# A change to a kernel

A Trainium2 kernel in raw Bass. Each change is traced through the code before it is run; then its result is given, and at the end why.

## The inputs

From the reference program:

~~~python
kernel_name = 'mk_flamingo_gated_d2_seqx_r8_9c915e'
~~~

The reference program's inputs, by name, type and shape:

~~~text
x: float32 [16, 64, 512]
ctx_4096: float32 [16, 64, 512]
mask_BxSxS2_ff1: float32 [16, 64, 64]
g_xattn: float32 [2]
g_ffn: float32 [2]
L0_xattn_Wq: float32 [64, 64]
L0_xattn_bq: float32 [64]
L0_xattn_Wk: float32 [64, 64]
L0_xattn_bk: float32 [64]
L0_xattn_Wv: float32 [64, 64]
L0_xattn_bv: float32 [64]
L0_xattn_Wo: float32 [64, 64]
L0_xattn_bo: float32 [64]
L0_ffn_gate: float32 [8, 16]
L0_ffn_kernel: float32 [512, 512]
L0_ffn_bias: float32 [512]
L0_ffn_lora_A: float32 [16, 32, 512]
L0_ffn_lora_B: float32 [16, 512, 32]
L0_ffn_lora_A_shared: float32 [32, 512]
L0_ffn_lora_B_shared: float32 [512, 32]
L1_xattn_wq: float32 [512, 4096]
L1_xattn_wk: float32 [512, 1024]
L1_xattn_wv: float32 [512, 1024]
L1_xattn_wo: float32 [4096, 512]
L1_ffn_router_w: float32 [4, 512]
L1_ffn_A: float32 [4, 16, 512]
L1_ffn_B: float32 [4, 512, 16]
~~~

## The kernel

This version passes the check below. Parts that the changes do not touch are left out, as marked.

~~~python
from contextlib import ExitStack
import numpy as np
import concourse.bass as bass
from concourse import mybir
F32 = mybir.dt.float32
F32R = mybir.dt.float32r
ALU = mybir.AluOpType
ACT = mybir.ActivationFunctionType
AX_X = mybir.AxisListType.X
P = 128
BATCH, SEQ, D = 16, 64, 512
PAIRS = BATCH * SEQ // P
# ... lines 13 to 20 left out
HALF = P // RANK
GROUPS, GH, DK = 8, 4, 128
MASKED = -1e9
HUGE = 3e38
EXPERTS, ERANK = 4, 16
MID = EXPERTS * ERANK
LORA_SCALE = 4.0
ds = bass.ds
def after(eng, sem, value):
    if not isinstance(value, int) or value > 0:
        eng.wait_ge(sem, value)
def three_passes(pe, out, weights, moving, k_steps, part=None):
    last = None
    for k in part or range(k_steps):
        wh, wl = weights(k)
        mh, ml = moving(k)
        for n, (w, m) in enumerate(((wl, mh), (wh, ml), (wh, mh))):
            last = pe.matmul(out, w, m, start=(k == 0 and n == 0), stop=(k == k_steps - 1 and n == 2))
    return last
class Pool:
    def __init__(self, nc, ctx, stage):
        self.nc, self.ctx, self.stage = nc, ctx, stage
    def sb(self, name, shape, dt=F32):
        return self.ctx.enter_context(self.nc.sbuf_tensor(f"{self.stage}_{name}", shape, dt))
    def ps(self, name, shape):
        return self.ctx.enter_context(self.nc.psum_tensor(f"{self.stage}_{name}", shape, F32))
    def sem(self, name):
        return self.ctx.enter_context(self.nc.semaphore(f"{self.stage}_{name}"))
class RowNorm:
# ... lines 50 to 55 left out
    def moments_of(self, dve, src, turn):
# ... lines 57 to 64 left out
        dve.tensor_scalar(self.moments[:, 1:2], self.moments[:, 1:2], EPS, None, ALU.add).then_inc(self.steps, 1)
# ... lines 66 to 71 left out
    def apply(self, dve, out, src, turn):
        dve.wait_ge(self.rooted, turn + 2)
        dve.tensor_scalar(out, src, self.moments[:, 0:1], self.rstd[:], ALU.subtract, ALU.mult)\
# ... lines 75 to 77 left out
def layer_0_attention(nc, a, x_all, ident, gates, k_dram, v_dram, ffn):
    with ExitStack() as ctx:
        al = Pool(nc, ctx, "a")
# ... lines 81 to 89 left out
        cosk, sink = al.sb("cosk", [P, SEQ]), al.sb("sink", [P, SEQ])
# ... lines 91 to 94 left out
        DEPTH = 6
# ... lines 96 to 113 left out
        q_ps, k_ps = al.ps("q_ps", [P, D]), al.ps("k_ps", [P, D])
        s_ps = al.ps("s_ps", [P, 2, D])
        e_ps = [al.ps("e_ps0", [P, D]), al.ps("e_ps1", [P, D])]
        e_ps = [s_ps[:, 0], s_ps[:, 1], e_ps[0][:], e_ps[1][:]]
        kv_ps = [al.ps("kv_ps0", [P, D]), al.ps("kv_ps1", [P, D])]
# ... lines 119 to 132 left out
        def ctx_low(eng, chunks, done):
            for k in chunks:
                eng.wait_ge(s["ctx_hi"], k + 1)
                eng.tensor_tensor(ctxTl[:, k], big[:, k], ctxTh[:, k].bitcast(F32), ALU.subtract).then_inc(done, 1)
# ... lines 137 to 183 left out
        def _(act):
# ... lines 185 to 192 left out
            def split_wk(g):
                act.wait_ge(s["wk_in"], 16 * g + 16)
                after(act, s["k1"], g)
                act.activation(wh[:], land[:], ACT.Copy).then_inc(s["whi"], 1)
            def take_tile(p):
                after(act, s["v1"], p)
                cols = ds(p * P, P)
                act.activation(tokh[:], ctxTh[:, :, cols].bitcast(F32), ACT.Copy)
                act.activation(tokl[:], ctxTl[:, :, cols].bitcast(F32), ACT.Copy).then_inc(s["tok"], 1)
# ... lines 202 to 209 left out
            def swap_k(p, h):
                act.wait_ge(s["kcos"], 2 * p + h + 1)
                after(act, s["kready"], 2 * p)
                act.activation(ksw[0:64, h], kv_ps[1 - h][64:128, :], ACT.Copy).then_inc(s["ksw"], 1)
                act.activation(ksw[64:128, h], kv_ps[1 - h][0:64, :], ACT.Copy).then_inc(s["ksw"], 1)
# ... lines 215 to 218 left out
            def high_part(p, i):
                act.wait_ge(s["prod"], WIN * p + halved[i] + 1)
                after(act, s["score"], WIN * p + (score_order.index(halved[i - 2]) + 1 if i >= 2 else 0))
                act.activation(prodh[:, i % 2], prod[:, halved[i] % DEPTH], ACT.Copy).then_inc(s["prod_hi"], 1)
            def body(p, more=True, before=True):
# ... lines 224 to 228 left out
                for h in range(2):
# ... lines 230 to 234 left out
                    act.activation(sT[:, h], s_ps[:, h], ACT.Copy).then_inc(s["sT_ev"], 1)
# ... lines 236 to 244 left out
                act.activation(vrow[:, 0], kv_ps[1][:], ACT.Copy).then_inc(s["v0_ev"], 1)
                act.wait_ge(s["norm"], p + 1)
                for w in range(WIN):
                    after(act, s["e"], WIN * p + max(w - 3, 0))
                    act.activation(rep[:, w % 4].rearrange("p t (h c) -> p t h c", c=HD0),
                                   probs[:, :, w, :].rearrange("p t (h o) -> p t h o", o=1)
                                   .broadcast_to([P, 4, ROWS0, HD0]), ACT.Copy).then_inc(s["rep"], 1)
                    if w == 2 and more:
                        k_evacuate(p + 1)
                    if w == 11:
                        act.wait_ge(s["v1"], p + 1)
                        act.activation(vrow[:, 1], kv_ps[0][:], ACT.Copy).then_inc(s["v1_ev"], 1)
# ... lines 257 to 259 left out
            for k in range(KT):
                act.wait_ge(ctxT_in[k], 16)
                act.activation(ctxTh[:, k], big[:, k], ACT.Copy).then_inc(s["ctx_hi"], 1)
# ... lines 263 to 266 left out
            act.activation(pick_r[:], pick[:], ACT.Copy).then_inc(s["pick_r"], 1)
# ... lines 268 to 274 left out
            act.activation(gbo[:], bias[:, 3:4], ACT.Copy, scale=gates[:, 0:1]).then_inc(s["gate"], 1)
            act.wait_ge(s["gate"], 2)
            v_evacuate(0)
            for k in range(KT):
                act.wait_ge(wv_in[k], 16)
                act.activation(wvh[:, k], big[:, k], ACT.Copy).then_inc(s["wv_hi"], 1)
# ... lines 281 to 290 left out
        def _(pool):
# ... lines 292 to 296 left out
            def split_wk(g):
                pool.wait_ge(s["whi"], g + 1)
                after(pool, s["k1"], g)
                pool.tensor_tensor(wl[:], land[:], wh[:].bitcast(F32), ALU.subtract).then_inc(s["wlo"], 1)
            def rotate_k(p, h):
# ... lines 302 to 304 left out
                kv = ksw[:, h].rearrange("p (b q) -> p b q", q=SEQ)
                pool.tensor_tensor(kv, kv, sink[:].rearrange("p (o q) -> p o q", o=1)
                                   .broadcast_to([P, D // SEQ, SEQ]), ALU.mult).then_inc(s["kt2"], 1)
                pool.wait_ge(s["kt2"], 2 * p + h + 1)
                pool.wait_ge(s["kcos"], 2 * p + h + 1)
                pool.tensor_tensor(krot[:, h], krot[:, h], ksw[:, h], ALU.add).then_inc(s["kready"], 1)
            def x_update(p):
                pool.wait_ge(s["o_ev"], p + 1)
                xp = tile_of(x_all, p)
                pool.tensor_tensor(xp, xp, otmp[:], ALU.add).then_inc(s["x_add"], 1)
            def sum_two(p, j):
                pool.wait_ge(s["ev"], WIN * p + 2 * j + 2)
                after(pool, s["quad"], QUADS * p + max(j // 2 - 1, 0))
                pool.tensor_tensor(evs[:, j % 4], ev[:, 2 * j % 4], ev[:, (2 * j + 1) % 4], ALU.add)\
                    .then_inc(s["pair"], 1)
            def low_part(p, i):
                pool.wait_ge(s["prod_hi"], len(halved) * (p - 1) + i + 1)
                pool.tensor_tensor(prodl[:, i % 2], prod[:, halved[i] % DEPTH], prodh[:, i % 2].bitcast(F32), ALU.subtract)\
# ... lines 323 to 342 left out
            for k in range(KT):
                pool.wait_ge(s["wv_hi"], k + 1)
                pool.tensor_tensor(wvl[:, k], big[:, k], wvh[:, k].bitcast(F32), ALU.subtract).then_inc(s["wv_lo"], 1)
# ... lines 346 to 351 left out
        def _(dve):
            def k_cos(p, h):
                dve.wait_ge(s[f"k{h}"], p + 1)
                after(dve, s["k_st"], 16 * p)
                dve.tensor_tensor(krot[:, h].rearrange("p (b q) -> p b q", q=SEQ),
                                  kv_ps[1 - h][:].rearrange("p (b q) -> p b q", q=SEQ),
                                  cosk[:].rearrange("p (o q) -> p o q", o=1).broadcast_to([P, D // SEQ, SEQ]),
# ... lines 359 to 364 left out
            def sum_four(p, m):
                dve.wait_ge(s["pair"], 8 * p + 2 * m + 2)
                after(dve, s["osum"], QUADS * p + max(m - 1, 0))
                dve.tensor_tensor(evq[:, m % 2], evs[:, 2 * m % 4], evs[:, (2 * m + 1) % 4], ALU.add)\
                   .then_inc(s["quad"], 1)
            def body(p, more=True, before=True):
                dve.wait_ge(s["l0q"], p + 1)
                dve.wait_ge(s["k_ev"], p + 1)
                for w in range(WIN):
# ... lines 374 to 379 left out
                    dve.scalar_tensor_tensor(prod[:, w % DEPTH], q_ps[:], bias[:, 0:1], kpad[:, w:w + D],
                                             ALU.add, ALU.mult).then_inc(s["prod"], 1)
# ... lines 382 to 402 left out
                dve.tensor_tensor(probs[:], scores, by_row(smax), ALU.subtract).then_inc(s["sub"], 1)
                k_cos(p, 1)
                dve.wait_ge(s["expd"], p + 1)
                dve.tensor_reduce(ssum[:], probs[:].rearrange("p t w r -> p t r w"), AX_X, ALU.add).then_inc(s["ssum"], 1)
# ... lines 407 to 428 left out
        def _(pe):
# ... lines 430 to 446 left out
            def body(p, more=True, before=True):
# ... lines 448 to 453 left out
                for n, w in enumerate(score_order if before else range(WIN)):
                    c = (7 - w % 8) * ROWS0
                    start, stop = n % 8 == 0, n % 8 == 7
                    if w in halved and before:
# ... lines 458 to 460 left out
                        last = pe.matmul(s_ps[:, w // 8], pick_r[:, c:c + P], prodh[:, i % 2], start=False, stop=stop)
                    else:
                        pe.wait_ge(s["prod"], WIN * p + w + 1)
                        last = pe.matmul(s_ps[:, w // 8], pick[:, c:c + P], prod[:, w % DEPTH], start=start, stop=stop)
                    last.then_inc(s["score"], 1)
# ... lines 466 to 477 left out
                for t in range(4):
                    for h in range(2):
                        c = (2 * (t % 2) + h) * P
                        last = pe.transpose(s_ps[:, t // 2, c:c + P], sT[:, h, t * P:t * P + P], ident[:])
                last.then_inc(s["sc"], 1)
# ... lines 483 to 495 left out
                for w in range(WIN):
                    pe.wait_ge(s["rep"], WIN * p + w + 1)
                    after(pe, s["ev"], WIN * p + max(w - 3, 0))
                    for t in range(4):
                        last = pe.transpose(e_ps[w % 4][:, t * P:t * P + P], rep[:, w % 4, t], ident[:])
                    last.then_inc(s["e"], 1)
                    if w in (2, 5, 8):
                        k = (w + 1) // 3
                        last = v_proj(1, [k])
                        if k == KT - 1:
                            last.then_inc(s["v1"], 1)
# ... lines 507 to 529 left out
class FfnInputs:
# ... lines 531 to 547 left out
    def effective_a(self, pe, bank, k):
# ... lines 549 to 551 left out
        for c in range(LORA_CHUNKS):
            last = pe.matmul(bank, self.lora_a[:, c, k * P:k * P + P], self.mix[:, c].rearrange("p b r -> p (b r)"),
                             start=(c == 0), stop=(c == LORA_CHUNKS - 1))
        last.then_inc(self.a, 1)
    def keep_a(self, act, bank, k):
        act.wait_ge(self.a, k + 1)
        act.activation(self.a_all[:, k, :, 0:RANK], bank.rearrange("p (b r) -> p b r", r=RANK), ACT.Copy)\
# ... lines 559 to 566 left out
def layer_0_ffn(nc, a, x_all, ident, gates, xTh, xTl, ffn, att):
    with ExitStack() as ctx:
        al = Pool(nc, ctx, "f")
# ... lines 570 to 578 left out
        t1_ps = al.ps("t1_ps", [P, KT, P])
        ax_ps = al.ps("ax_ps", [P, 2 * RANK])
        axT_ps = al.ps("axT_ps", [2 * RANK, P])
        out_ps = al.ps("out_ps", [P, 2, D])
        t2_ps = al.ps("t2_ps", [P, KT, P])
# ... lines 584 to 616 left out
        def _(act):
            def transposed(p):
                act.wait_ge(s["t1"], p + 1)
                after(act, s["base"], p)
                act.activation(xnT[:], t1_ps[:], ACT.Copy).then_inc(s["t1_ev"], 1)
            def middle(p):
                act.wait_ge(s["ax"], p + 1)
                after(act, s["axT"], p)
                act.activation(ax[:], ax_ps[:], ACT.Copy).then_inc(s["ax_ev"], 1)
                act.wait_ge(s["axT"], p + 1)
                after(act, s["out"], p)
                act.activation(axT[0:2 * RANK, :], axT_ps[:], ACT.Copy).then_inc(s["axT_ev"], 1)
            def high(p):
                act.wait_ge(s["t2"], p + 1)
                act.activation(xTh[:, :, ds(p * P, P)], t2_ps[:], ACT.Copy).then_inc(s["hi"], 1)
            for h in range(2):
                act.wait_ge(s["eff"], h + 1)
                for q in range(HALF):
                    act.activation(b_all[0:RANK, h * HALF + q], out_ps[q * RANK:q * RANK + RANK, h], ACT.Copy)\
# ... lines 636 to 649 left out
        def _(dve):
# ... lines 651 to 653 left out
            def update(p, more=True):
                xp = tile_of(x_all, p)
                dve.wait_ge(s["out"], p + 1)
                dve.scalar_tensor_tensor(xp, tile_of(out_ps, p % 2), gates[:, 2:3], xp, ALU.mult, ALU.add).then_inc(s["x2"], 1)
# ... lines 658 to 663 left out
            def low(p):
                dve.wait_ge(s["hi"], p + 1)
                cols = ds(p * P, P)
                dve.tensor_tensor(xTl[:, :, cols], t2_ps[:], xTh[:, :, cols].bitcast(F32), ALU.subtract)\
# ... lines 668 to 682 left out
        def _(pe):
            def effective_b(h):
                for c in range(LORA_CHUNKS):
                    last = pe.matmul(out_ps[:, h], mix[:, c, h * HALF:h * HALF + HALF].rearrange("p b r -> p (b r)"),
                                     lora_b[:, c], start=(c == 0), stop=(c == LORA_CHUNKS - 1))
                last.then_inc(s["eff"], 1)
            def transpose(p):
                pe.wait_ge(norm1.applied, p + 1)
                after(pe, s["t1_ev"], p)
                for k in range(KT):
                    last = pe.transpose(t1_ps[:, k], xn[:, k * P:k * P + P], ident[:])
                last.then_inc(s["t1"], 1)
            def base(p):
                pe.wait_ge(s["t1_ev"], p + 1)
                after(pe, s["ax_ev"], p)
                for k in range(KT):
                    last = pe.matmul(ax_ps[:], xnT[:, k], a_all[:, k, ds(p, 1), :].rearrange("p o r -> p (o r)"),
                                     start=(k == 0), stop=(k == KT - 1))
                last.then_inc(s["ax"], 1)
                if not isinstance(p, int) or p >= 2:
                    pe.wait_ge(s["x2"], p - 1)
                for k in range(KT):
# ... lines 705 to 707 left out
                    last = pe.matmul(tile_of(out_ps, p % 2), xnT[:, k], kern[:, k], start=(k == 0), stop=False)
                    if k == 2:
                        pe.transpose(axT_ps[:], ax[:], ident[:]).then_inc(s["axT"], 1)
                last.then_inc(s["base"], 1)
            def again(p):
                pe.wait_ge(norm2.applied, p + 1)
                after(pe, s["lo"], p)
                for k in range(KT):
                    last = pe.transpose(t2_ps[:, k], xn2[:, k * P:k * P + P], ident[:])
                last.then_inc(s["t2"], 1)
# ... lines 718 to 750 left out
class Experts:
# ... lines 752 to 768 left out
    def b_high(self, act):
        act.wait_ge(self.loaded, 16 * self.LOADS)
        act.activation(self.bh[:], self.b[:], ACT.Copy).then_inc(self.b_hi, 1)
    def b_low(self, pool):
        pool.wait_ge(self.b_hi, 1)
        pool.tensor_tensor(self.bl[:], self.b[:], self.bh[:].bitcast(F32), ALU.subtract).then_inc(self.b_lo, 1)
# ... lines 775 to 780 left out
    def transpose(self, pe, ident, t_ps, t):
        if 0 <= t < PAIRS:
            pe.wait_ge(self.norm.applied, t + 1)
            after(pe, self.t_ev, t)
            for k in range(KT):
                last = pe.transpose(t_ps[:, k], self.xn[:, t % 2, k * P:k * P + P], ident[:])
            last.then_inc(self.t, 1)
    def copy(self, act, t_ps, t):
        act.wait_ge(self.t, t + 1)
        after(act, self.m, t - 1)
        act.activation(self.xnT[:, t % 2], t_ps[:], ACT.Copy).then_inc(self.t_ev, 1)
    def logits(self, pe, m_ps, t):
        if t == 0:
            pe.wait_ge(self.loaded, 16 * self.LOADS)
        if 0 <= t < PAIRS:
            pe.wait_ge(self.t_ev, t + 1)
            after(pe, self.m_ev, t)
            for k in range(KT):
                last = pe.matmul(m_ps[:], self.xnT[:, t % 2, k], self.router_a[:, k], start=(k == 0), stop=(k == KT - 1))
            last.then_inc(self.m, 1)
    def keep(self, dve, m_ps, t):
        if t >= 0:
            dve.wait_ge(self.m, t + 1)
            dve.tensor_copy(self.mid[:, t], m_ps[:]).then_inc(self.m_ev, 1)
class AttentionInputs:
    def __init__(self, al, k_dram, v_dram):
        self.cosq, self.sinq = al.sb("cosq", [P, SEQ]), al.sb("sinq", [P, SEQ])
        self.cap = al.sb("cap", [P, PAIRS, 2, SEQ])
        self.wq_land = al.sb("wq_land", [P, KT, GH * DK])
        self.wqh, self.wql = al.sb("wqh", [P, KT, GH * DK], F32R), al.sb("wql", [P, KT, GH * DK], F32R)
        self.wo_land = al.sb("wo_land", [P, GH, D])
        self.kT = al.sb("kT", [P, PAIRS * P])
        self.vr = al.sb("vr", [P, PAIRS, DK])
        self.s = {n: al.sem(n) for n in ("tab_in", "mask_in", "wq_in", "wo_in", "k_in", "v_in", "wq_hi", "wq_lo", "q")}
        self.a_ps = [al.ps("a_ps0", [P, D]), al.ps("a_ps1", [P, D])]
        self.k_dram, self.v_dram = k_dram, v_dram
    def load_wq(self, sp, a, g):
        sp.dma_start(self.wq_land[:], a["wq"].rearrange("(k p) n -> p k n", p=P)[:, :, ds(g * (GH * DK), GH * DK)])\
          .then_inc(self.s["wq_in"], 16)
    def load_wo(self, sp, a, g):
        sp.dma_start(self.wo_land[:], a["wo"].rearrange("(h p) n -> p h n", p=P)[:, ds(g * GH, GH), :])\
# ... lines 822 to 824 left out
    def load_v(self, sp, g):
        sp.dma_start(self.vr[:], self.v_dram[ds(g, 1)].rearrange("o p t n -> p (o t) n")).then_inc(self.s["v_in"], 16)
    def load_first(self, sp, a):
        self.load_wq(sp, a, 0)
        sp.dma_start(self.cosq[:], a["cosq"]).then_inc(self.s["tab_in"], 16)
        sp.dma_start(self.sinq[:], a["sinq"]).then_inc(self.s["tab_in"], 16)
        for h in (0, 64):
            sp.dma_start(self.cap[h:h + 64].rearrange("p t b k -> p (t b) k"), a["mask"].rearrange("b q k -> q b k"))\
              .then_inc(self.s["mask_in"], 16)
        self.load_k(sp, 0)
        self.load_wo(sp, a, 0)
        self.load_v(sp, 0)
        sp.wait_ge(self.s["wq_lo"], KT)
        self.load_wq(sp, a, 1)
    def q_tile(self, pe, bank, i, xTh, xTl):
        h, half = i % GH, i // GH
        three_passes(pe, bank, lambda k: (self.wqh[:, k, h * DK:h * DK + DK], self.wql[:, k, h * DK:h * DK + DK]),
                     lambda k: (xTh[:, k, half * D:half * D + D], xTl[:, k, half * D:half * D + D]), KT)\
            .then_inc(self.s["q"], 1)
    def wq_high(self, act, g):
        act.wait_ge(self.s["wq_in"], 16 * g + 16)
        for k in range(KT):
            act.activation(self.wqh[:, k], self.wq_land[:, k], ACT.Copy).then_inc(self.s["wq_hi"], 1)
    def wq_low(self, pool, g, part=None):
        for k in part or range(KT):
            pool.wait_ge(self.s["wq_hi"], KT * g + k + 1)
            pool.tensor_tensor(self.wql[:, k], self.wq_land[:, k], self.wqh[:, k].bitcast(F32), ALU.subtract)\
                .then_inc(self.s["wq_lo"], 1)
def layer_1_attention(nc, a, x_all, gates, ident, xTh, xTl, att, experts):
    with ExitStack() as ctx:
        al = Pool(nc, ctx, "g")
        cosq, sinq, cap, wqh, wql = att.cosq, att.sinq, att.cap, att.wqh, att.wql
        wo_land, kT, vr = att.wo_land, att.kT, att.vr
        woh, wol = al.sb("woh", [P, GH, D], F32R), al.sb("wol", [P, GH, D], F32R)
        qT = al.sb("qT", [P, BATCH, GH, SEQ])
        qcos, qsw = al.sb("qcos", [P, 2, D]), al.sb("qsw", [P, 2, D])
        S = al.sb("S", [P, PAIRS, 2, P])
        smax, ssum, srec = (al.sb(n, [P, PAIRS, 4]) for n in ("smax", "ssum", "srec"))
        PT = al.sb("PT", [P, PAIRS, 2 * P])
# ... lines 864 to 870 stand in the diff
            "t", "pt", "av", "ohi", "olo", "wo", "x")}
        s.update(att.s)
        xt_ps, m_ps = al.ps("xt_ps", [P, KT, P]), al.ps("m_ps", [P, MID + EXPERTS])
        QT = 2 * GH
        CH = 4
# ... lines 876 to 883 stand in the diff
        def late(g):
            return not isinstance(g, int) or g > 0
        per_seq = "p (b q) -> p b q"
        block = ctx.enter_context(nc.Block())
        @block.sync
        def _(sp):
            experts.load(sp, a)
            def group(g, wq=True):
                if wq:
                    sp.wait_ge(s["wq_lo"], KT * g + 2 * KT)
                    att.load_wq(sp, a, g + 2)
                sp.wait_ge(s["score"], CH * g + CH)
                att.load_k(sp, g + 1)
                sp.wait_ge(s["wo_lo"], GH * g + GH)
                att.load_wo(sp, a, g + 1)
                sp.wait_ge(s["av"], PAIRS * g + PAIRS)
                att.load_v(sp, g + 1)
            group(0)
            with sp.Fori(1, GROUPS - 2) as g:
                group(g)
            group(GROUPS - 2, wq=False)
        @block.scalar
        def _(act):
            def swap(g, i, first=False):
                n = QT * g + i
                act.wait_ge(s["q"], n + 1)
                if not first or i >= 2:
                    act.wait_ge(s["qrot"], n - 1)
                for h in (0, 64):
                    act.activation(qsw[h:h + 64, i % 2], bank("q", i, first)[64 - h:128 - h, :], ACT.Copy)\
                       .then_inc(s["qsw"], 1)
            def wo_high(g, high):
                act.wait_ge(s["wo_in"], 16 * g + 16)
                for h in range(GH):
                    act.activation(high[:, h], wo_land[:, h], ACT.Copy).then_inc(s["wo_hi"], 1)
            def exp(g, c):
                act.wait_ge(s["sub"], CH * g + c + 1)
                t = S[:, 2 * c:2 * c + 2]
                act.activation(t, t, ACT.Exp).then_inc(s["expd"], 1)
            def group(g, q=True, wq=True):
                def out_high(t):
# ... lines 925 to 931 stand in the diff
                exp(g, 0)
                exp(g, 1)
                exp(g, 2)
                if q and late(g):
                    act.wait_ge(s["wo"], PAIRS * g)
                    wo_high(g, woh)
                if not q:
                    transposed(0)
                    transposed(1)
                    out_high(0)
                if late(g):
                    exp(g, 3)
                for i in range(AHEAD):
                    if i == 1 and not late(g):
                        exp(g, 3)
                    if i == AHEAD - 1 and q:
                        transposed(0)
                        transposed(1)
                    if q:
# ... lines 951 to 970 stand in the diff
                        experts.copy(act, xt_ps, t)
            for i in range(QT):
                swap(0, i, first=True)
            act.wait_ge(s["q"], QT)
            att.wq_high(act, 1)
            group(0)
            experts.b_high(act)
            with act.Fori(1, GROUPS - 2) as g:
                group(g)
            group(GROUPS - 2, wq=False)
            group(GROUPS - 1, q=False, wq=False)
        @block.gpsimd
        def _(pool):
            def sine(g, i):
                n = QT * g + i
                pool.wait_ge(s["qsw"], 2 * n + 2)
                t = qsw[:, i % 2].rearrange(per_seq, q=SEQ)
                pool.tensor_tensor(t, t, sinq[:].rearrange("p (o q) -> p o q", o=1).broadcast_to([P, D // SEQ, SEQ]),
                                   ALU.mult).then_inc(s["qsin"], 1)
            def wo_low(g, high, low):
                for h in range(GH):
                    pool.wait_ge(s["wo_hi"], GH * g + h + 1)
                    pool.tensor_tensor(low[:, h], wo_land[:, h], high[:, h].bitcast(F32), ALU.subtract)\
                        .then_inc(s["wo_lo"], 1)
            def group(g, q=True, wq=True):
                if q:
                    if late(g):
                        wo_low(g, woh, wol)
                    for i in range(QT):
                        sine(g + 1, i)
                        if i == AHEAD - 1 and not late(g):
                            wo_low(g, woh, wol)
                    if wq:
                        att.wq_low(pool, g + 2)
                    else:
                        wo_low(g + 1, wqh, wql)
            pool.wait_ge(s["tab_in"], 32)
            for i in range(QT):
# ... lines 1009 to 1011 left out
            experts.b_low(pool)
# ... lines 1013 to 1016 left out
            experts.norm.start(pool)
            for t in range(PAIRS):
                experts.norm.root(pool, t)
        @block.vector
        def _(dve):
# ... lines 1022 to 1026 left out
            dve.tensor_scalar(flat, flat, MASKED, None, ALU.add).then_inc(s["cap0"], 1)
            dve.wait_ge(s["cap0"], 2)
            def cosine(g, i, first=False):
                n = QT * g + i
                dve.wait_ge(s["qsw"], 2 * n + 2)
                dve.tensor_tensor(qcos[:, i % 2].rearrange(per_seq, q=SEQ),
                                  bank("q", i, first)[:].rearrange(per_seq, q=SEQ),
                                  cosq[:].rearrange("p (o q) -> p o q", o=1).broadcast_to([P, D // SEQ, SEQ]),
                                  ALU.mult).then_inc(s["qcos"], 1)
            def rotate(g, i):
                n = QT * g + i
                if i == 0:
                    after(dve, s["score"], CH * g)
                dve.wait_ge(s["qcos"], n + 1)
                dve.wait_ge(s["qsin"], n + 1)
                h, half = i % GH, i // GH
                dve.tensor_tensor(qT[:, half * 8:half * 8 + 8, h, :], qcos[:, i % 2].rearrange(per_seq, q=SEQ),
                                  qsw[:, i % 2].rearrange(per_seq, q=SEQ), ALU.add).then_inc(s["qrot"], 1)
            def rows(t, c):
                return t[:, 2 * c:2 * c + 2].rearrange("p t n -> p (t n)").rearrange("p (n o) -> p n o", o=1)\
                    .broadcast_to([P, 8, SEQ])
            def chunk(c):
                return S[:, 2 * c:2 * c + 2].rearrange("p t h n -> p (t h n)").rearrange("p (n k) -> p n k", k=SEQ)
            def stat(t, c):
                return t[:, 2 * c:2 * c + 2].rearrange("p t n -> p (t n)")
            def group(g, q=True):
                def limit(c):
                    dve.wait_ge(s["score"], CH * g + c + 1)
                    for t in range(2):
                        last = dve.tensor_tensor(
                            S[:, 2 * c + t], s_ps[c % 2][:, t * 2 * P:(t + 1) * 2 * P].rearrange("p (h n) -> p h n", h=2),
                            cap[:, 2 * c + t].rearrange("p b k -> p (b k)").rearrange("p (o n) -> p o n", o=1)
                            .broadcast_to([P, 2, P]), ALU.min)
                    last.then_inc(s["cap"], 1)
                def less_max(c):
                    dve.wait_ge(s["cap"], CH * g + c + 1)
                    dve.tensor_reduce(stat(smax, c), chunk(c), AX_X, ALU.max).then_inc(s["mx"], 1)
                    dve.wait_ge(s["mx"], CH * g + c + 1)
                    dve.tensor_tensor(chunk(c), chunk(c), rows(smax, c), ALU.subtract).then_inc(s["sub"], 1)
                def normalise(c):
                    dve.wait_ge(s["expd"], CH * g + c + 1)
                    dve.tensor_reduce(stat(ssum, c), chunk(c), AX_X, ALU.add).then_inc(s["ssum"], 1)
                    dve.wait_ge(s["ssum"], CH * g + c + 1)
                    dve.reciprocal(stat(srec, c), stat(ssum, c)).then_inc(s["srec"], 1)
                    dve.wait_ge(s["srec"], CH * g + c + 1)
                    dve.tensor_tensor(chunk(c), chunk(c), rows(srec, c), ALU.mult).then_inc(s["norm"], 1)
# ... lines 1073 to 1080 stand in the diff
                    dve.scalar_tensor_tensor(x_all[:, t], bank("out", t)[:], gates[:, 1:2], x_all[:, t],
                                             ALU.mult, ALU.add).then_inc(s["x"], 1)
                after(dve, s["t"], PAIRS * g)
                limit(0)
                limit(1)
                less_max(0)
                limit(2)
                less_max(1)
                limit(3)
                normalise(0)
                less_max(2)
                if late(g):
                    add(g - 1, PAIRS - 2)
                normalise(1)
                if late(g):
                    add(g - 1, PAIRS - 1)
                if not q:
                    out_low(0)
                if not late(g):
                    cosine(g + 1, 0)
                less_max(3)
                normalise(2)
                if not q:
                    out_low(1)
                for i in range(AHEAD):
                    if q and (i or late(g)):
                        cosine(g + 1, i)
                    if i == 0:
# ... lines 1109 to 1126 stand in the diff
                    experts.keep(dve, m_ps, PAIRS - 5)
                    add(g, PAIRS - 1)
                    experts.moments(dve, x_all, s["x"], PAIRS * g, PAIRS - 1)
                    experts.keep(dve, m_ps, PAIRS - 4)
                    experts.apply(dve, x_all, PAIRS - 1)
                    for t in range(PAIRS - 3, PAIRS):
                        experts.keep(dve, m_ps, t)
            for i in range(QT + 1):
                if i < QT:
                    cosine(0, i, first=True)
                if i:
                    rotate(0, i - 1)
            group(0)
            with dve.Fori(1, GROUPS - 1) as g:
                group(g)
            group(GROUPS - 1, q=False)
        @block.tensor
        def _(pe):
            def wait_bank(g, kind, i, q=True):
                n = place[kind, i] - 2
                while not q and n >= 0 and order[n][0] == "q":
                    n -= 2
                if n < 0:
                    pe.wait_ge(s["x"], PAIRS * g + i - 1)
                elif order[n][0] == "q":
                    pe.wait_ge(s["qcos"], QT * (g + 1) + order[n][1] + 1)
                elif order[n][0] == "out":
                    pe.wait_ge(s["x"], PAIRS * g + order[n][1] + 1)
                elif late(g):
                    pe.wait_ge(s["x"], PAIRS * (g - 1) + order[n][1] + 1)
                else:
                    pe.wait_ge(s["qcos"], QT)
            def project_q(g, i, first=False):
                if i == 0:
                    pe.wait_ge(s["wq_lo"], KT * g + KT)
                if not first:
                    wait_bank(g - 1, "q", i)
                elif i >= 2:
                    pe.wait_ge(s["qcos"], i - 1)
                att.q_tile(pe, bank("q", i, first)[:], i, xTh, xTl)
            def group(g, q=True):
                pe.wait_ge(s["k_in"], 16 * g + 16)
                for c in range(CH):
                    if c % 2 == 0:
                        pe.wait_ge(s["qrot"], QT * g + GH * (1 + c // 2))
                    if c < 2:
                        after(pe, s["pt"], PAIRS * g)
                    else:
                        pe.wait_ge(s["cap"], CH * g + c - 1)
                    for t in range(2):
                        for h in range(2):
                            for b in range(2):
                                n = 4 * c + 2 * t + b
                                col = ((2 * t + h) * 2 + b) * SEQ
                                for side in range(2):
                                    last = pe.matmul(s_ps[c % 2][side * SEQ:side * SEQ + SEQ, col:col + SEQ],
                                                     qT[:, n, 2 * h + side, :], kT[:, n * SEQ:n * SEQ + SEQ],
# ... lines 1184 to 1194 stand in the diff
                def project_out(g, t, kind="out", parts=(woh, wol)):
# ... lines 1196 to 1202 stand in the diff
                def transpose(t):
                    pe.wait_ge(s["norm"], CH * g + t // 2 + 1)
                    if t >= 2:
                        pe.wait_ge(s["pt"], PAIRS * g + t - 1)
                    for h in range(2):
                        last = pe.transpose(s_ps[t % 2][:, h * P:h * P + P], S[:, t, h], ident[:])
                    last.then_inc(s["t"], 1)
                if late(g):
                    for t in LATE:
                        project_out(g - 1, t, "late")
                if q:
                    for i in range(AHEAD - 1):
                        project_q(g + 1, i)
                pe.wait_ge(s["cap"], CH * g + CH)
                transpose(0)
                transpose(1)
# ... lines 1219 to 1233 stand in the diff
                    project_out(g, PAIRS - 1, parts=parts)
                    for t in range(PAIRS - 3, PAIRS + 1):
                        experts.transpose(pe, ident, xt_ps, t)
                        experts.logits(pe, m_ps, t - 1)
            for i in range(1, QT):
                project_q(0, i, first=True)
            group(0)
            with pe.Fori(1, GROUPS - 1) as g:
                group(g)
            group(GROUPS - 1, q=False)
def layer_1_ffn(nc, a, x_all, ident, gates, experts, out):
    with ExitStack() as ctx:
        al = Pool(nc, ctx, "h")
        mid, first = experts.mid, experts.first
        g4 = al.sb("g4", [P, 1])
        beats = al.sb("beats", [P, PAIRS, EXPERTS, EXPERTS])
        ties = al.sb("ties", [P, PAIRS, EXPERTS, EXPERTS])
        rank = al.sb("rank", [P, PAIRS, EXPERTS])
        chosen = al.sb("chosen", [P, PAIRS, EXPERTS])
        top = al.sb("top", [P, PAIRS])
        e = al.sb("e", [P, PAIRS, EXPERTS])
        total = al.sb("total", [P, PAIRS])
        inverse = al.sb("inverse", [P, PAIRS])
        weighed = al.sb("weighed", [P, PAIRS, 2, MID])
        parts = al.sb("parts", [P, 2, P], F32R)
        t_ps = [al.ps(f"t_ps{i}", [P, P]) for i in range(2)]
        d_ps = [al.ps(f"d_ps{i}", [P, D]) for i in range(2)]
        s = {n: al.sem(n) for n in ("g4", "gate", "expd", "weighed", "mt", "m_hi", "m_lo", "d", "x", "out")}
        block = ctx.enter_context(nc.Block())
        @block.sync
        def _(sp):
            out_rows = out.rearrange("(t p) d -> p t d", p=P)
            for t in range(PAIRS):
                sp.wait_ge(s["x"], t + 1)
                sp.dma_start(out_rows[:, t], x_all[:, t]).then_inc(s["out"], 16)
            sp.wait_ge(s["out"], 16 * PAIRS)
        @block.scalar
        def _(act):
            act.activation(g4[:], gates[:, 3:4], ACT.Copy, scale=LORA_SCALE).then_inc(s["g4"], 1)
            act.wait_ge(s["gate"], 1)
            act.activation(e[:], e[:], ACT.Exp).then_inc(s["expd"], 1)
            for t in range(PAIRS):
                act.wait_ge(s["mt"], t + 1)
                after(act, s["d"], t - 1)
                act.activation(parts[:, t % 2], t_ps[t % 2][:], ACT.Copy).then_inc(s["m_hi"], 1)
        @block.vector
        def _(dve):
# ... lines 1281 to 1293 left out
            link(dve.tensor_tensor(beats[:], beats[:], ties[:], ALU.add))
            link(dve.tensor_reduce(rank[:], beats[:], AX_X, ALU.add))
            link(dve.tensor_scalar(chosen[:], rank[:], 1.5, None, ALU.is_lt))
            link(dve.tensor_reduce(top[:], logits, AX_X, ALU.max))
            dve.tensor_tensor(e[:], logits, top[:].rearrange("p (t o) -> p t o", o=1)
                              .broadcast_to([P, PAIRS, EXPERTS]), ALU.subtract).then_inc(s["gate"], 1)
            dve.wait_ge(s["expd"], 1)
            link(dve.tensor_tensor(e[:], e[:], chosen[:], ALU.mult))
            link(dve.tensor_reduce(total[:], e[:], AX_X, ALU.add))
# ... lines 1303 to 1311 left out
            def low(t):
                dve.wait_ge(s["m_hi"], t + 1)
                rows = parts[MID:, t % 2]
                dve.tensor_tensor(rows, t_ps[t % 2][MID:, :], rows.bitcast(F32), ALU.subtract).then_inc(s["m_lo"], 1)
# ... lines 1316 to 1319 left out
            for t in range(PAIRS):
# ... lines 1321 to 1325 left out
                dve.scalar_tensor_tensor(x_all[:, t], d_ps[t % 2][:], g4[:], x_all[:, t], ALU.mult, ALU.add)\
                   .then_inc(s["x"], 1)
        @block.tensor
        def _(pe):
            pe.wait_ge(experts.b_lo, 1)
            def delta(t):
                pe.wait_ge(s["m_lo"], t + 1)
                after(pe, s["x"], t - 1)
                pe.matmul(d_ps[t % 2][:], parts[:, t % 2], experts.bl[:], start=True, stop=False)
                pe.matmul(d_ps[t % 2][:], parts[:, t % 2], experts.bh[:], start=False, stop=True).then_inc(s["d"], 1)
# ... lines 1336 to 1342 left out
def flamingo_gated(nc, a, out):
    k_dram = nc.dram_tensor("k_scratch", (GROUPS, P, PAIRS * P), F32, kind="Internal").ap()
    v_dram = nc.dram_tensor("v_scratch", (GROUPS, P, PAIRS, DK), F32, kind="Internal").ap()
    with ExitStack() as ctx:
        al = Pool(nc, ctx, "all")
# ... lines 1348 to 1352 left out
        al = Pool(nc, ctx, "att")
# ... lines 1354 to 1357 left out
        experts = Experts(Pool(nc, ctx, "exp"))
        layer_1_attention(nc, a, x_all, gates, ident, xTh, xTl, att, experts)
        layer_1_ffn(nc, a, x_all, ident, gates, experts, out)
def rotary_tables(scale):
    freq = 1.0 / np.float32(10000.0) ** (np.arange(0, DK, 2, dtype=np.float32) / np.float32(DK))
    angle = (np.arange(SEQ, dtype=np.float32)[:, None] * freq[None, :]).T.astype(np.float64)
# ... lines 1364 to 1376 left out
def kernel(**inputs):
# ... lines 1378 to 1380 left out
    rows = BATCH * SEQ
    arrays = {
# ... lines 1383 to 1395 left out
        "wq": i["L1_xattn_wq"], "wk": i["L1_xattn_wk"], "wv": i["L1_xattn_wv"], "wo": i["L1_xattn_wo"],
# ... lines 1397 to 1402 left out
    for name, array in arrays.items():
        feed[f"in_{name}"] = np.ascontiguousarray(array)
        a[name] = nc.dram_tensor(f"in_{name}", array.shape, F32, kind="ExternalInput").ap()
    out = nc.dram_tensor("out_x", (rows, D), F32, kind="ExternalOutput").ap()
    flamingo_gated(nc, a, out)
    result = run_bass_kernel_spmd(nc, [feed], core_ids=[0])
    return result.results[0]["out_x"].reshape(BATCH, SEQ, D)
~~~

## The check

Each version is built for the chip and then run in the instruction-level simulator with its race detector on. The run must end, and the outputs must be finite and agree with the reference within bounds. A version can fail by a data race, a semaphore race, a deadlock, NaN or inf, wrong values, a read of memory that it has not written, or a refusal by the build. The simulator fills memory that was never written with NaN and refuses most reads of bytes that still belong to an earlier tile.

## Change 1, to the kernel above

~~~diff
--- before.py
+++ after.py
@@ -864,7 +864,7 @@
         oh, ol = al.sb("oh", [P, 2, GH, 2, SEQ], F32R), al.sb("ol", [P, 2, GH, 2, SEQ], F32R)
         a_ps = att.a_ps
         s_ps = [al.ps("s_ps0", [P, D]), al.ps("s_ps1", [P, D])]
-        o_ps = [al.ps(f"o_ps{b}", [P, GH, SEQ]) for b in range(2)]
+        o_ps = [al.ps(f"o_ps{b}", [P, 2, GH, SEQ]) for b in range(2)]
         s = {n: al.sem(n) for n in (
             "cap0", "wo_hi", "wo_lo",
             "qsw", "qcos", "qsin", "qrot", "score", "cap", "mx", "sub", "expd", "ssum", "srec", "norm",
@@ -876,8 +876,8 @@
         AHEAD = 3
         LATE = range(PAIRS - 2, PAIRS)
         order = [("late", t) for t in LATE] + [("q", i) for i in range(AHEAD)]
-        for t in range(PAIRS + 1):
-            order += [("q", t + AHEAD)] * (t + AHEAD < QT) + [("out", t - 1)] * (t > 0)
+        for u in range(0, PAIRS, 2):
+            order += [("q", i) for i in (u + AHEAD, u + AHEAD + 1) if i < QT] + [("out", u), ("out", u + 1)]
         place = {use: n for n, use in enumerate(order)}
         def bank(kind, i, first=False):
             return a_ps[(i if first else place[kind, i]) % 2]
@@ -925,7 +925,12 @@
                     act.wait_ge(s["av"], PAIRS * g + t + 1)
                     after(act, s["wo"], PAIRS * g + max(t - 1, 0))
                     for b in range(2):
-                        act.activation(oh[:, t % 2, :, b], o_ps[b][:], ACT.Copy).then_inc(s["ohi"], 1)
+                        act.activation(oh[:, t % 2, :, b], o_ps[b][:, t % 2], ACT.Copy).then_inc(s["ohi"], 1)
+                def two_high(u):
+                    act.wait_ge(s["av"], PAIRS * g + u + 2)
+                    after(act, s["wo"], PAIRS * g + u)
+                    for b in range(2):
+                        act.activation(oh[:, :, :, b], o_ps[b][:], ACT.Copy).then_inc(s["ohi"], 2)
                 def transposed(t):
                     act.wait_ge(s["t"], PAIRS * g + t + 1)
                     act.activation(PT[:, t], s_ps[t % 2][:, 0:2 * P], ACT.Copy).then_inc(s["pt"], 1)
@@ -951,20 +956,24 @@
                         swap(g + 1, i)
                 if not late(g):
                     wo_high(g, woh)
-                for t in range(PAIRS):
-                    if q or t:
-                        out_high(t)
-                    if t + 2 < PAIRS:
-                        transposed(t + 2)
-                    if q and t + AHEAD < QT:
-                        swap(g + 1, t + AHEAD)
-                    if t + AHEAD == QT and q:
-                        act.wait_ge(s["q"], QT * (g + 2))
+                for u in range(0, PAIRS if q else 0, 2):
+                    two_high(u)
+                    if u + 2 < PAIRS:
+                        transposed(u + 2)
+                        transposed(u + 3)
+                    for i in range(u + AHEAD, min(u + AHEAD + 2, QT)):
+                        swap(g + 1, i)
+                    if u + AHEAD + 1 == QT:
                         if wq:
                             att.wq_high(act, g + 2)
                         else:
                             wo_high(g + 1, wqh)
-                    if not q and t >= 3:
+                for t in range(0 if q else PAIRS):
+                    if t:
+                        out_high(t)
+                    if t + 2 < PAIRS:
+                        transposed(t + 2)
+                    if t >= 3:
                         experts.copy(act, xt_ps, t - 3)
                 if not q:
                     for t in range(PAIRS - 3, PAIRS):
@@ -1073,8 +1082,13 @@
                 def out_low(t):
                     for b in range(2):
                         dve.wait_ge(s["ohi"], 2 * (PAIRS * g + t) + b + 1)
-                        dve.tensor_tensor(ol[:, t % 2, :, b], o_ps[b][:], oh[:, t % 2, :, b].bitcast(F32),
+                        dve.tensor_tensor(ol[:, t % 2, :, b], o_ps[b][:, t % 2], oh[:, t % 2, :, b].bitcast(F32),
                                           ALU.subtract).then_inc(s["olo"], 1)
+                def two_low(u):
+                    for b in range(2):
+                        dve.wait_ge(s["ohi"], 2 * (PAIRS * g + u) + 2 * b + 2)
+                        dve.tensor_tensor(ol[:, :, :, b], o_ps[b][:], oh[:, :, :, b].bitcast(F32),
+                                          ALU.subtract).then_inc(s["olo"], 2)
                 def add(g, t):
                     dve.wait_ge(s["wo"], PAIRS * g + t + 1)
                     after(dve, s["x"], PAIRS * g + t)
@@ -1109,18 +1123,21 @@
                         normalise(3)
                     if q and i < AHEAD - 1:
                         rotate(g + 1, i)
-                for t in range(PAIRS):
-                    if q or t > 1:
+                for u in range(0, PAIRS if q else 0, 2):
+                    two_low(u)
+                    for i in range(u + AHEAD, min(u + AHEAD + 2, QT + 1)):
+                        rotate(g + 1, i - 1)
+                        if i < QT:
+                            cosine(g + 1, i)
+                    if u not in LATE:
+                        add(g, u)
+                        add(g, u + 1)
+                for t in range(0 if q else PAIRS):
+                    if t > 1:
                         out_low(t)
-                    if q and t + AHEAD <= QT:
-                        rotate(g + 1, t + AHEAD - 1)
-                    if q and t + AHEAD < QT:
-                        cosine(g + 1, t + AHEAD)
-                    if not q:
-                        experts.keep(dve, m_ps, t - 5)
-                    if t and (t - 1 not in LATE or not q):
+                    experts.keep(dve, m_ps, t - 5)
+                    if t:
                         add(g, t - 1)
-                    if not q and t:
                         experts.moments(dve, x_all, s["x"], PAIRS * g, t - 1)
                         experts.apply(dve, x_all, t - 1)
                 if not q:
@@ -1184,11 +1201,12 @@
                                                      start=True, stop=True)
                     last.then_inc(s["score"], 1)
                 def attend(t):
-                    pe.wait_ge(s["pt"], PAIRS * g + t + 1)
-                    after(pe, s["olo"], 2 * (PAIRS * g + t))
+                    if not q or t % 2 == 0:
+                        pe.wait_ge(s["pt"], PAIRS * g + t + (2 if q else 1))
+                        after(pe, s["olo"], 2 * (PAIRS * g + t))
                     for b in range(2):
                         r = slice(b * SEQ, b * SEQ + SEQ)
-                        last = pe.matmul(o_ps[b][:].rearrange("p h q -> p (h q)"), vr[r, t, :], PT[r, t, :],
+                        last = pe.matmul(o_ps[b][:, t % 2].rearrange("p h q -> p (h q)"), vr[r, t, :], PT[r, t, :],
                                          start=True, stop=True)
                     last.then_inc(s["av"], 1)
                 parts = (wqh, wql) if not q else (woh, wol)
@@ -1196,7 +1214,7 @@
                     if t == 0:
                         pe.wait_ge(s["wo_lo"], GH * g + GH)
                     wait_bank(g, kind, t, q)
-                    pe.wait_ge(s["olo"], 2 * (PAIRS * g + t) + 2)
+                    pe.wait_ge(s["olo"], 2 * (PAIRS * g + (t + 1 - t % 2 if q or kind == "late" else t)) + 2)
                     three_passes(pe, bank("out", t)[:], lambda h: (oh[:, t % 2, h].rearrange("p b q -> p (b q)"),
                                             ol[:, t % 2, h].rearrange("p b q -> p (b q)")),
                                  lambda h: (parts[0][:, h], parts[1][:, h]), GH).then_inc(s["wo"], 1)
@@ -1219,15 +1237,24 @@
                 if q:
                     project_q(g + 1, AHEAD - 1)
                 pe.wait_ge(s["v_in"], 16 * g + 16)
-                for t in range(PAIRS):
+                for u in range(0, PAIRS if q else 0, 2):
+                    attend(u)
+                    attend(u + 1)
+                    if u + 2 < PAIRS:
+                        transpose(u + 2)
+                        transpose(u + 3)
+                    for i in range(u + AHEAD, min(u + AHEAD + 2, QT)):
+                        project_q(g + 1, i)
+                    if u not in LATE:
+                        project_out(g, u)
+                        project_out(g, u + 1)
+                for t in range(0 if q else PAIRS):
                     attend(t)
                     if t + 2 < PAIRS:
                         transpose(t + 2)
-                    if q and t + AHEAD < QT:
-                        project_q(g + 1, t + AHEAD)
-                    if t and (t - 1 not in LATE or not q):
+                    if t:
                         project_out(g, t - 1, parts=parts)
-                    if not q and t >= 3:
+                    if t >= 3:
                         experts.transpose(pe, ident, xt_ps, t - 3)
                         experts.logits(pe, m_ps, t - 4)
                 if not q:
~~~

### Trace

1. The hunks in order, with PAIRS = QT = 8, CH = GH = 4, AHEAD = 3, LATE = 6, 7:
 - `o_ps[b]` grows from [P,4,64] to [P,2,4,64] fp32, 1024 to 2048 bytes per partition.
 - `order` is rebuilt in pairs, which moves `place` and `bank` over the two `a_ps` banks.
 - ACT: `out_high` reads half `t % 2`. New `two_high` covers both halves and increments `ohi` by 2.
 - ACT loop is split into a paired loop (q) and a single loop (not q). The wait on `s["q"]` is dropped.
 - DVE: `out_low` reads a half. New `two_low` increments `olo` by 2. The loop is split likewise.
 - PE: `attend` waits once per pair and writes a half. The `olo` wait of `project_out` is rounded up to the pair. The loop is split.

2. PSUM space. `a_ps` 2 × 2048, `s_ps` 2 × 2048, `o_ps` 2 × 2048, `xt_ps` 2048 and `m_ps` 68 × 4 = 272 bytes make 14608 of 16384. Rounded up to banks this is 2+2+2+1+1 = 8, which fits. Each `o_ps[b]` fills exactly one bank. One half is 256 fp32 columns, within a single bank.

3. Do two `attend` calls in one bank destroy each other? `attend(u)` writes half 0 and `attend(u+1)` half 1, each `start=True, stop=True`. The Trainium skill's PSUM page says the first-matmul flag clears bits, not data, over the bank. Neither half is accumulated later, so half 0 survives. Row tiles differ by b (`r` is 0:64 or 64:128), but b also selects the bank, so two row tiles never write one bank.

4. Could ACT or DVE read a bank while PE writes it? For q, `two_high(u)` waits `av` >= 8g+u+2, after both attends. Matmuls complete in order, so the single increment covers both b. The next `attend(u+2)` waits `olo` >= 16g+2u+4. Two DVE instructions of 2 each per pair give exactly 16g+2u+4 after `two_low(u)`. For not q, `attend(t)` waits `olo` >= 2(56+t), so `out_low(t-1)` is finished before the other half is written. Skipping the wait at odd t for q is covered by the even t one.

5. ACT against DVE on a bank: `two_low` b=0 waits `ohi` >= 2(8g+u)+2, reached by the first `two_high` instruction. b=1 waits +4, reached by the second. While DVE reads `o_ps[0]`, ACT may read `o_ps[1]`, a separate bank. Each count has one incrementing engine, in order. The group total stays 16, so `Fori` arithmetic continues: group 1 starts at `ohi` = `olo` = 16.

6. Is an increment of 2 legal on a compute instruction? The skill's overview lists 1 for compute and 16 for DMA. That may describe the usual amount or a limit. `then_inc` takes the amount as an argument, and no printed line restricts it. This stays a small risk of refusal.

7. Operands. `oh[:, :, :, b]` is [P,2,4,64], with element steps 512, 128, 1. `o_ps[b][:]` has the same shape. `two_low` has one PSUM input and one SBUF input, fp32, both from partition 0. Three free dimensions already occur in `beats` ([P,8,4,4]) with `tensor_tensor`, and the two outer steps here combine anyway (512 = 4 × 128).

8. Reuse of `oh`/`ol`. `two_high(u)` overwrites both slots and waits `wo` >= 8g+u. At u=2 that is `project_out` 0 and 1; at u=6, 4 and 5; at u=0 of the next group, 8g covers late 6 and 7. `two_low` follows through `ohi`. `project_out(t)` waits for the pair: t=0 gives 16g+4, t=1 the same, late 6 and 7 give 16(g-1)+16. Group 7's own calls use 2(56+t)+2, matching the single increments; its late calls take the pair form through `kind == "late"`.

9. `order` by position: late6 0, late7 1, q0 2, q1 3, q2 4, q3 5, q4 6, out0 7, out1 8, q5 9, q6 10, out2 11, out3 12, q7 13, out4 14, out5 15, out6 16, out7 17. PE's issue order for q is the same: q3 q4 out0 out1, q5 q6 out2 out3, q7 out4 out5. So position minus 2 is the bank's real previous user. out6 is even and out7 odd, like late6 and late7, so `bank("out", t)` agrees for late calls. For late6, n = -2 gives `x` >= 8G+5, which is out4's add, bank 0. Late7 gives 8G+6, out5, bank 1.

10. Group 7 without q: out0 steps 5, 3, 1 to late7; out1 steps 6, 4, 2, 0 to late6; out2 to out0; out3 to out1; out4 (14) to out3, both bank 0; out5 steps 13, 11 to out2, bank 1; out6 to out4; out7 to out5. All are the real previous users.

11. Was the dropped `act.wait_ge(s["q"], QT * (g + 2))` needed? It guarded `wqh`. The new place is u=4 (4+3+1 = 8), after `swap(g+1, 7)`. That swap waits `s["q"]` >= n+1 = 8(g+1)+8 = 8(g+2), the same value. The guard remains, for `wo_high(g + 1, wqh)` too.

12. Deadlock, u=0. ACT: `two_high(0)`, `transposed(2)`, `transposed(3)`, `swap` 3, 4. PE: attend 0, 1; transpose 2, 3; q3, q4; out0, out1. DVE: `two_low(0)`, rotate 2, cosine 3, rotate 3, cosine 4, add 0, add 1. attend(0) waits `pt` >= 8g+2, from the prelude's two `transposed`. q3 and q4 need cosines 1 and 2, from DVE's prelude. `swap(4)` needs `qrot` for rotate 2, after `two_low(0)`, whose source precedes that swap on ACT. out0 and out1 need cosines 3 and 4, ahead of the adds on DVE.

13. u=2: q5 and q6 need adds 0 and 1, done at u=0. `swap(6)` needs rotate 4, after `two_low(2)`. u=4: DVE's range is 7, 8, so rotate 6, cosine 7, rotate 7, then adds 4, 5; q7 needs add 2. u=6: attends and `two_high`/`two_low` only, no add since 6 is in LATE. All eight rotations and cosines are present. `cosine(i)` waits for `swap(i)`, which waits for `rotate(i-2)`, so `qcos` slots are free. `wq_high(g+2)` depends on SP's load at the start of its group g, not on later ACT work.

14. `s_ps` and `PT`: `transpose(3)` waits `pt` >= 8g+2, so bank 1 has been evacuated. ACT takes t=2, 3 in order. The next group's scores still wait for all `pt` of this one. `vr` is reloaded after `av` >= 8g+8.

15. The not-q loops keep the old sequence: ACT skips `out_high(0)`, already issued. DVE skips 0 and 1, already issued. PE, `keep`, `moments` and `experts` keep their t offsets.

16. Weighing: no fault appears in banks, counts, reuse or progress. The riskiest new access is the whole-bank read of `o_ps[b]` between paired attends, closed by `after(pe, s["olo"], 2 * (PAIRS * g + t))` at even t and by `av` at u+2. The rest is the increment of 2 from step 6. The forecast is a pass.

Verdict before the run: it passes the check (chance of passing: 88 in 100).

### Result

The version passed the check. It also gave the right result on a Trainium2 chip.

## Why change 1 passed

A near version failed with a data race:

~~~text
PsumBankConflict: PSUM bank conflict (core 0): DVE READ(g_o_ps0) and the earlier Activation READ(g_o_ps0) both use PSUM bank 4, partitions 0-31, and nothing orders them: the earlier instruction is Activation instruction #376 and engine DVE is only synchronized with Activation instructions through #374.
Prior Instruction I-2528 : ACT Activation wait:S[g_av]>=2 out=[dt.float32r@g_oh_set+512:[[1024, 128], [128, 4], [1, 64]]] in=[dt.float32@g_o_ps0_set+256:[[512, 128], [1, 256]], 0, 1, 0] func=ActivationFunctionType.Copy  update:S[g_ohi]++1
[cut]
~~~

From that version to this one:

~~~diff
--- before.py
+++ after.py
@@ -923,8 +923,13 @@
             def group(g, q=True, wq=True):
                 def out_high(t):
-                    act.wait_ge(s["av"], PAIRS * g + (t - t % 2 + 2 if q else t + 1))
+                    act.wait_ge(s["av"], PAIRS * g + t + 1)
                     after(act, s["wo"], PAIRS * g + max(t - 1, 0))
                     for b in range(2):
                         act.activation(oh[:, t % 2, :, b], o_ps[b][:, t % 2], ACT.Copy).then_inc(s["ohi"], 1)
+                def two_high(u):
+                    act.wait_ge(s["av"], PAIRS * g + u + 2)
+                    after(act, s["wo"], PAIRS * g + u)
+                    for b in range(2):
+                        act.activation(oh[:, :, :, b], o_ps[b][:], ACT.Copy).then_inc(s["ohi"], 2)
                 def transposed(t):
                     act.wait_ge(s["t"], PAIRS * g + t + 1)
@@ -953,6 +958,5 @@
                     wo_high(g, woh)
                 for u in range(0, PAIRS if q else 0, 2):
-                    out_high(u)
-                    out_high(u + 1)
+                    two_high(u)
                     if u + 2 < PAIRS:
                         transposed(u + 2)
@@ -1081,4 +1085,9 @@
                         dve.tensor_tensor(ol[:, t % 2, :, b], o_ps[b][:, t % 2], oh[:, t % 2, :, b].bitcast(F32),
                                           ALU.subtract).then_inc(s["olo"], 1)
+                def two_low(u):
+                    for b in range(2):
+                        dve.wait_ge(s["ohi"], 2 * (PAIRS * g + u) + 2 * b + 2)
+                        dve.tensor_tensor(ol[:, :, :, b], o_ps[b][:], oh[:, :, :, b].bitcast(F32),
+                                          ALU.subtract).then_inc(s["olo"], 2)
                 def add(g, t):
                     dve.wait_ge(s["wo"], PAIRS * g + t + 1)
@@ -1116,6 +1125,5 @@
                         rotate(g + 1, i)
                 for u in range(0, PAIRS if q else 0, 2):
-                    out_low(u)
-                    out_low(u + 1)
+                    two_low(u)
                     for i in range(u + AHEAD, min(u + AHEAD + 2, QT + 1)):
                         rotate(g + 1, i - 1)
@@ -1207,5 +1215,5 @@
                         pe.wait_ge(s["wo_lo"], GH * g + GH)
                     wait_bank(g, kind, t, q)
-                    pe.wait_ge(s["olo"], 2 * (PAIRS * g + t) + 2)
+                    pe.wait_ge(s["olo"], 2 * (PAIRS * g + (t + 1 - t % 2 if q or kind == "late" else t)) + 2)
                     three_passes(pe, bank("out", t)[:], lambda h: (oh[:, t % 2, h].rearrange("p b q -> p (b q)"),
                                             ol[:, t % 2, h].rearrange("p b q -> p (b q)")),
~~~

The easiest place to break is `o_ps[b]`: one full bank now holds two tiles, and both ACT and DVE read it.

In the near version ACT ran `out_high(u)` and then `out_high(u + 1)`, one instruction per half. `out_low(u)` with b = 0 waits only for `ohi` >= 1 at the start, which covers ACT through #374. The message names #376: input `g_o_ps0_set+256` and output `g_oh_set+512`, that is `out_high(1)`, b = 0. It reads half 1 of the bank whose half 0 DVE reads. The rule comes from the message and the Trainium skill's PSUM page: two engines on one bank and the same partitions conflict, reads included, even in different columns.

Here `two_high` reads each bank once, with `o_ps[b][:]`, and `two_low` waits for `2 * (PAIRS * g + u) + 2 * b + 2`. DVE therefore enters a bank only after ACT's sole read of it for that pair. The following pair is held back by `after(pe, s["olo"], 2 * (PAIRS * g + t))` at even t. Because each `two_low` instruction adds 2, `project_out` rounds its wait up to the whole pair.

The old kernel attended one tile at a time. That `olo` wait held tile t + 1 until DVE had finished tile t. Group 7 still works this way.

The trace in hindsight. The forecast was right. Step 5 decided it: the b = 0 wait is met by the first `two_high` instruction and the b = 1 wait by the second, so the two engines sit in different banks. Step 4 closes the next pair with 16g+2u+4, and step 8 closes the rounded `olo` wait. Step 16 ranked PE against the readers as riskiest, while the near run shows ACT against DVE inside a pair, which step 5 had already closed. The result settles step 6: an increment of 2 on a compute instruction was accepted by the build and ran correctly on the chip. Step 2 took KT as 4, whose definition is left out; the build accepted the space.

To carry over. When two tiles are packed into one PSUM bank and two engines evacuate it, check that the second engine's wait covers every read the first makes of that bank, not only the read of its own columns, or that the first engine's later read is held back until the second engine has finished. If increments are merged, recount every wait on that semaphore.
